# A change to a kernel

A Trainium2 kernel in raw Bass. Each change is traced through the code before it is run; then its result is given, and at the end why.

## The inputs

From the reference program:

~~~python
kernel_name = 'mk_gnn_resnorm_d4_gnn_r16_e4ee1d'
~~~

The reference program's inputs, by name, type and shape:

~~~text
x: float32 [6250, 64]
src: int32 [200000]
dst: int32 [200000]
edge_attr_16: float32 [200000, 16]
edge_attr_8: float32 [200000, 8]
edge_weight: float32 [200000]
L0_gnn_W_rad1: float32 [8, 64]
L0_gnn_b_rad1: float32 [64]
L0_gnn_W_rad2: float32 [64, 64]
L0_gnn_b_rad2: float32 [64]
L0_gnn_W_sph1: float32 [16, 64]
L0_gnn_b_sph1: float32 [64]
L0_gnn_W_sph2: float32 [64, 64]
L0_gnn_b_sph2: float32 [64]
L0_gnn_Wq: float32 [64, 64]
L0_gnn_Wk: float32 [64, 64]
L0_gnn_Wv: float32 [64, 64]
L2_gnn_W1: float32 [32, 68]
L2_gnn_b1: float32 [32]
L2_gnn_W2: float32 [6, 32]
L2_gnn_b2: float32 [6]
L3_gnn_W1: float32 [64, 64]
L3_gnn_b1: float32 [64]
L3_gnn_W2: float32 [64, 64]
L3_gnn_b2: float32 [64]
~~~

## The kernel

This version passes the check below. Parts that the changes do not touch are left out, as marked.

~~~python
import concourse.bass as bass
from concourse import mybir
from contextlib import ExitStack, nullcontext
import numpy as np
F32, BF16, I32, I16, U8 = mybir.dt.float32, mybir.dt.bfloat16, mybir.dt.int32, mybir.dt.int16, mybir.dt.uint8
ALU, ACT, AX = mybir.AluOpType, mybir.ActivationFunctionType, mybir.AxisListType
N_NODES, D = 6250, 64
N_EDGES = 200000
NB = 50
NL = N_NODES // NB
TE = 125
NT = N_EDGES // TE
G = 8
NG = NT // G
# ... lines 15 to 20 left out
HOT = BF16
# ... lines 22 to 42 left out
        sb = lambda name, shape, dt: ctx.enter_context(nc.sbuf_tensor(f"prep_{name}", shape, dt))
        sem = ctx.enter_context(Semaphores(nc))
# ... lines 45 to 109 left out
def sort_edges(nc, io, tbl, key_rows, block_rows, sorted_rows, zeros, zeroed, n_spilled):
    with ExitStack() as ctx:
        sb = lambda name, shape, dt: ctx.enter_context(nc.sbuf_tensor(f"sort_{name}", shape, dt))
        pb = lambda name, shape: ctx.enter_context(nc.psum_tensor(f"sort_{name}", shape, F32))
        sem = ctx.enter_context(Semaphores(nc))
        two = range(2)
        iota_blocks = sb("iota_blocks", [TE, NB], F32)
        tri = sb("tri", [TE, 2, TE], F32)
        before = sb("before", [TE, 2, TE], BF16)
# ... lines 119 to 161 left out
        padded, taken = sem.of_pool_dma("padded"), sem("taken")
        H = G // 2
        N_CONST = 16 * 12
        with nc.Block() as blk:
# ... lines 166 to 243 left out
            def _(pe):
# ... lines 245 to 278 left out
                def prefixes(n):
# ... lines 280 to 282 left out
                    nc.tensor.matmul(ps_f[0:TE, G:2 * G], ones[:], spills[:], start=True, stop=True,
                                     skip_group_check=True).then_inc(prefixed, 1)
# ... lines 285 to 291 left out
            def _(dve):
# ... lines 293 to 315 left out
                STEPS = 12
                def places(g, it, u, done):
                    at = STEPS * g + 2 if done else STEPS * g + 1
# ... lines 319 to 322 left out
                    for j in range(G):
                        last = dve.scalar_tensor_tensor(same[:, j, :], key_row[u][:, j * TE:(j + 1) * TE],
# ... lines 325 to 362 left out
                at = STEPS * NG
# ... lines 364 to 370 left out
def project(nc, tag, x, weights, out, ident, n_out):
    with ExitStack() as ctx:
        sb = lambda name, shape, dt: ctx.enter_context(nc.sbuf_tensor(f"{tag}_{name}", shape, dt))
        pb = lambda name, shape: ctx.enter_context(nc.psum_tensor(f"{tag}_{name}", shape, F32))
        sem = ctx.enter_context(Semaphores(nc))
        two = range(2)
# ... lines 377 to 380 left out
        taken = sem("taken")
# ... lines 382 to 436 left out
        sem = ctx.enter_context(Semaphores(nc))
# ... lines 438 to 461 left out
Q_LOAD = 5
S_LOAD = 2 * Q_LOAD
GROUP = D + 1
MW = 3 * GROUP + 1
N_QUADS = N_RP * QUADS
N_LOADS = N_QUADS // Q_LOAD
def build_graph(nc, sorted_rows, q_parts, kv_parts, iota1, ident16, node_sums, w_all, hot_rows, src_rows, counts,
                counts_t):
    QW, ONES, REST, SUM, KEPT = 2, 2, 4, 5, 6
    RING = 5
    with ExitStack() as ctx:
        sb = lambda name, shape, dt: ctx.enter_context(nc.sbuf_tensor(f"graph_{name}", shape, dt))
        pb = lambda name, shape, dt=F32: ctx.enter_context(nc.psum_tensor(f"graph_{name}", shape, dt))
        sem = ctx.enter_context(Semaphores(nc))
        two = range(2)
# ... lines 477 to 479 left out
        hot = [sb(f"hot{b}", [128, 2, 2, Q_LOAD, 128, 2], BF16) for b in two]
# ... lines 481 to 486 left out
        parts = [sb(f"parts{i}", [128, 4, MW], F32) for i in range(RING)]
# ... lines 488 to 498 left out
        looked, qws, products, alphas, msgs = (sem(n) for n in ("looked", "qws", "products", "alphas", "msgs"))
        lanes_kept, ones_kept, first_rests, rests, summed, added = (
            sem(n) for n in ("lanes_kept", "ones_kept", "first_rests", "rests", "summed", "sums_added"))
        taken, cleared, iota_made = sem("taken"), sem("cleared"), sem("iota_made")
# ... lines 503 to 507 left out
        class Quad:
# ... lines 509 to 518 left out
            def pair(self):
                return self.g // QUADS if self.it is None else 2 * self.it + self.g // QUADS
# ... lines 521 to 526 left out
            def src(self):
                h = self.load % (QUADS // Q_LOAD)
                return slice(h * S_LOAD, (h + 1) * S_LOAD)
        with nc.Block() as blk:
            @blk.sync
            def _(sp):
# ... lines 533 to 548 left out
                def load(x):
                    if x.it is not None or x.load >= 2:
                        sp.wait_ge(qws, x.n - Q_LOAD)
                        sp.sem_inc(taken, 1)
                        sp.wait_ge(ones_kept, x.n - Q_LOAD)
                        sp.sem_inc(taken, 1)
                    sp.dma_start(edges[x.b][:].rearrange("r h s c -> r h (s c)"),
                                 by_slot[x.rows(), :, x.src(), :].rearrange("h r s c -> r h (s c)"))\
                      .then_inc(loaded[x.b], 16)
# ... lines 558 to 571 left out
            def _(pool):
                high = lambda p, i: p[:].bitcast(BF16)[:, :, 2 * i * GROUP + 1:2 * (i + 1) * GROUP:2]
                def first_rest(x, beside):
# ... lines 575 to 578 left out
                    pool.sem_inc(taken, 1)
# ... lines 580 to 583 left out
                def second_rest(x):
                    p = parts[x.g % RING]
                    pool.wait_ge(first_rests, x.n + 1)
                    pool.tensor_tensor(p[:, :, 2 * GROUP:3 * GROUP], p[:, :, GROUP:2 * GROUP], high(p, 1),
                                       ALU.subtract).then_inc(rests, 1)
# ... lines 589 to 602 left out
            def _(act):
                def turn(x):
                    act.wait_ge(turned, x.n + 1)
                    if x.j == 0 and (x.it is not None or x.load >= 2):
                        act.wait_ge(looked, x.n - Q_LOAD)
                        act.wait_ge(stored_s[x.b], 16 * x.loads_before(1))
                    act.activation(hot_t[x.b][:, :, :, x.s, :].rearrange("p e t v d -> p e t (v d)"),
                                   ps_t[x.g % 2][:].rearrange("p e t v d -> p e t (v d)"),
                                   ACT.Copy).then_inc(turned_sb, 1)
                def keep_weights(x):
                    act.activation(w_all[:, x.rows(), x.src()], edges[x.b][:, :, :, W], ACT.Copy)
                def keep_ones(x):
                    if x.it is not None or x.g >= RING:
                        act.wait_ge(summed, x.n - (RING - 1))
                    act.activation(parts[x.g % RING][:, :, D:MW:MW - 1 - D].rearrange("p (t v) c -> p t v c", t=2),
                                   edges[x.b][:, :, x.s, W:W + 2], ACT.Copy).then_inc(ones_kept, 1)
                def keep_counts(x, v):
# ... lines 620 to 623 left out
                    act.activation(st_t[x.b][:, 2 * x.j + v, :, :], ps_c[v][:, 1], ACT.Copy).then_inc(counts_sb, 1)
# ... lines 625 to 638 left out
            def _(pe):
                def transposes(x):
# ... lines 641 to 643 left out
                    for t in two:
                        for v in two:
                            for e in two:
                                last = nc.tensor.transpose(ps_t[x.g % 2][:, e, t, v], hot[x.b][:, e, t, x.j, :, v],
                                                           ident16[:])
                    last.then_inc(turned, 1)
                def count(x):
                    for v in two:
                        if x.it is not None or x.g >= 1:
                            pe.wait_ge(counts_sb, 2 * x.n + (v - 1))
                        for t in two:
                            dst, src = (hot[x.b][:, e, t, x.j, :, v] for e in two)
                            nc.tensor.matmul(ps_c[v][:, 1, t], dst, src, start=True, stop=True, skip_group_check=True)
                            last = nc.tensor.matmul(ps_c[v][:, 0, t], src, dst, start=True, stop=True,
                                                    skip_group_check=True)
                        last.then_inc(counted, 1)
                def look_up(x):
# ... lines 661 to 666 left out
                    for t in two:
# ... lines 668 to 670 left out
                        for v in two:
                            s = 2 * x.sp + v
                            d_t, s_t = (hot_t[x.b][0:NL, e, t, 2 * x.j + v] for e in two)
                            for i in range(3):
                                nc.tensor.matmul(ps_q[:, 2 * t + v], d_t, q[:, i], start=i == 0, stop=i == 2,
                                                 skip_group_check=True)
                            for i in range(3):
                                last = nc.tensor.matmul(ps_kv[u][:, 2 * t + v], s_t, kv_parts[:, s, i], start=i == 0,
                                                        stop=i == 2, skip_group_check=True)
                    last.then_inc(looked, 1)
                def add_up(x):
                    p16 = parts[x.g % RING][:].bitcast(BF16)
                    pe.wait_ge(rests, x.n + 1)
                    if x.sp == 0 and (x.it is not None or x.g >= QUADS):
                        pe.wait_ge(added, x.pair())
# ... lines 686 to 688 left out
                    for t in two:
                        for v in two:
                            last = nc.tensor.matmul(ps_o[:, t, 0:MW], hot[x.b][:, 0, t, x.j, :, v],
                                                    p16[:, 2 * t + v, 1::2], start=False, stop=True,
                                                    skip_group_check=True)
                    last.then_inc(summed, 1)
# ... lines 695 to 709 left out
            def _(dve):
# ... lines 711 to 716 left out
                def one_hots(x):
                    if x.j == 0:
# ... lines 719 to 721 left out
                        dve.wait_ge(lanes_kept, x.load + 1 if x.it is None else
                                    2 * QUADS // Q_LOAD * x.it + (x.load + 1))
                    for e in two:
                        last = dve.tensor_tensor(hot[x.b][:, e, :, x.j], iota2[:].unsqueeze(1).to_broadcast([128, 2, 128, 2]),
                                                 lanes[x.b][:, e, :, x.s].unsqueeze(2).to_broadcast([128, 2, 128, 2]),
                                                 ALU.is_equal)
                    last.then_inc(hots, 1)
                def q_times_w(x):
                    dve.wait_ge(looked, x.n + 1)
# ... lines 731 to 746 left out
                def message(x):
                    dve.wait_ge(alphas, x.n + 1)
                    if x.it is not None or x.g >= RING:
                        dve.wait_ge(summed, x.n - (RING - 1))
                    dve.tensor_tensor(parts[x.g % RING][:, :, 0:D].rearrange("p b (a c) -> p b a c", c=8),
                                      ps_kv[x.g % 2][:, :, D:2 * D].rearrange("p b (a c) -> p b a c", c=8),
                                      alpha[:].rearrange("p (b a) -> p b a", b=4).unsqueeze(3)
                                      .to_broadcast([128, 4, 8, 8]), ALU.mult).then_inc(msgs, 1)
# ... lines 755 to 760 left out
                dve.tensor_copy(iota2[:], iota1[:].unsqueeze(2).to_broadcast([128, 128, 2])).then_inc(iota_made, 1)
# ... lines 762 to 787 left out
def spill_messages(nc, io, sorted_rows, qkv_rows, y_rows, y_sb, n_spilled, ident):
    YW = D + 2
    with ExitStack() as ctx:
        sb = lambda name, shape, dt: ctx.enter_context(nc.sbuf_tensor(f"spill_{name}", shape, dt))
        pb = lambda name, shape, dt=F32: ctx.enter_context(nc.psum_tensor(f"spill_{name}", shape, dt))
        sem = ctx.enter_context(Semaphores(nc))
        edges = sb("edges", [TE, ROW], F32)
        before = sb("before", [TE, TE], F32)
# ... lines 796 to 802 left out
        msg = sb("msg", [TE, YW], F32)
# ... lines 804 to 808 left out
        step, taken, y_in = sem("step"), sem("taken"), sem("y_in")
        with nc.Block() as blk:
            @blk.sync
            def _(sp):
# ... lines 813 to 817 left out
                with sp.Fori(0, n) as t:
                    sp.wait_ge(added, 16 * t)
                    sp.sem_inc(taken, 1)
                    sp.dma_start(edges[:], sorted_rows[bass.ds(N_SLOTS + t * TE, TE), :]).then_inc(loaded, 16)
                sp.wait_ge(added, 16 * n)
                sp.sem_inc(taken, 1)
                sp.dma_start(y_sb, y_rows[0:N_NODES, :].rearrange("(p b) c -> p (b c)", b=NB)).then_inc(y_in, 16)
                sp.wait_ge(y_in, 16)
            @blk.gpsimd
            def _(pool):
# ... lines 828 to 830 left out
                with pool.Fori(0, n) as t:
                    pool.wait_ge(ids, t + 1)
                    pool.sem_inc(taken, 1)
                    pool.indirect_dma_start(out=of_dst[:], out_offset=None, in_=qkv_rows,
                                            in_offset=bass.IndirectOffsetOnAxis(dst_at[:, 0:1], 0)).then_inc(rows, 16)
                    pool.indirect_dma_start(out=of_src[:], out_offset=None, in_=qkv_rows,
                                            in_offset=bass.IndirectOffsetOnAxis(src_at[:, 0:1], 0)).then_inc(rows, 16)
                    pool.wait_ge(ready, t + 1)
                    pool.sem_inc(taken, 1)
# ... lines 840 to 843 left out
            def _(pe):
                n = pe.value_load(n_spilled[0:1, 0:1], min_val=1, max_val=NT + 1)
                with pe.Fori(0, n) as t:
# ... lines 847 to 850 left out
                    nc.tensor.matmul(ps_sum[0:TE, 0:YW], same[:], msg[:], start=True, stop=True).then_inc(summed, 1)
# ... lines 852 to 906 left out
def layer_norm(nc, tag, x, add, scale, tmp, out=None, out_rows=None):
    with ExitStack() as ctx:
        sb = lambda name, shape, dt: ctx.enter_context(nc.sbuf_tensor(f"{tag}_{name}", shape, dt))
# ... lines 910 to 942 left out
def spread(nc, tag, n_passes, matrix, gather, scatter, io, sorted_rows, rows, y_rows, n_spilled,
           ident, xs, parts, sums, y_sb, post_vector, post_scalar, before_vector=None):
    MC = matrix.shape[3]
    HR = NB // 2
    N2 = 24
    DVE_S = 15
    with ExitStack() as ctx:
        sb = lambda name, shape, dt: ctx.enter_context(nc.sbuf_tensor(f"{tag}_{name}", shape, dt))
        pb = lambda name, shape, dt=F32: ctx.enter_context(nc.psum_tensor(f"{tag}_{name}", shape, dt))
        sem = ctx.enter_context(Semaphores(nc))
        two = range(2)
        mat = [[sb(f"mat{u}{h}", [128, HR, MC], matrix.dtype) for h in two] for u in two]
        cast = [[sb(f"cast{u}{h}", [128, HR, MC], BF16) for h in two] for u in two]
        ps = [pb(f"ps{u}", [128, 512]) for u in two]
        edges = sb("edges", [TE, ROW], F32)
        before = sb("before", [TE, TE], F32)
# ... lines 959 to 964 left out
        msg, total = sb("msg", [TE, D], F32), sb("total", [TE, D], F32)
# ... lines 966 to 970 left out
        row_done, row_kept, step, taken = sem("row_done"), sem("row_kept"), sem("step"), sem("taken")
# ... lines 972 to 976 left out
        with nc.Block() as blk:
            @blk.sync
            def _(sp):
# ... lines 980 to 983 left out
                with passes(sp) as k:
                    sp.wait_ge(xs_ready, k + 1)
                    sp.sem_inc(taken, 1)
                    sp.dma_start(rows.rearrange("(p b) d -> p (b d)", b=NB),
                                 xs[:].rearrange("p b d -> p (b d)")).then_inc(table, 16)
                    sp.dma_start(y_rows.rearrange("(p b) c -> p (b c)", b=YB), zeros[:]).then_inc(table, 16)
                    with sp.Fori(0, n) as t:
                        sp.wait_ge(added, (k * n + t) * 16)
                        sp.sem_inc(taken, 1)
                        sp.dma_start(edges[:], sorted_rows[bass.ds(N_SLOTS + t * TE, TE), :]).then_inc(got, 16)
                    sp.wait_ge(added, (k * n + n) * 16)
                    sp.sem_inc(taken, 1)
# ... lines 996 to 999 left out
            def _(pool):
                n = count(pool)
                pool.memset(zeros[:], 0.0).then_inc(cleared, 1)
                with passes(pool) as k:
                    pool.wait_ge(table, 32 * k + 32)
                    pool.sem_inc(taken, 1)
                    with pool.Fori(0, n) as t:
                        pool.wait_ge(ids, k * n + t + 1)
                        pool.sem_inc(taken, 1)
# ... lines 1009 to 1012 left out
                        pool.sem_inc(taken, 1)
# ... lines 1014 to 1017 left out
            def _(act):
                def load(r, u):
                    for h in two:
                        src = matrix[bass.ds(r, 1), :, h * HR:(h + 1) * HR, :] if not isinstance(r, int) else \
                            matrix[r:r + 1, :, h * HR:(h + 1) * HR, :]
                        act.dma_start(mat[u][h][:].rearrange("p s d -> p (s d)"),
                                      src.rearrange("a p s d -> (a p) (s d)")).then_inc(loaded[u][h], 16)
# ... lines 1025 to 1047 left out
            def _(pe):
                n = count(pe)
                pe.sem_inc(row_done, B_ROW)
                with passes(pe) as k:
                    def dst_rows(r2):
                        for u in two:
                            r = 2 * r2 + u
                            pe.wait_ge(row_kept, k * NB + r)
                            for h in two:
                                for by in (cast_a, cast_v):
                                    pe.wait_ge(by, (k * NB + r) * 2 + (h + 1))
                                for s in range(HR):
                                    b = h * HR + s
                                    last = nc.tensor.matmul(ps[u][:, 0:3 * D], cast[u][h][0:NL, s, :],
                                                            parts[:, b].rearrange("p i d -> p (i d)"),
                                                            start=b == 0, stop=b == NB - 1)
                            last.then_inc(row_done, 1)
                    pe.wait_ge(xs_ready, k + 1)
                    pe.sem_inc(taken, 1)
                    with pe.Fori(0, N2 // 2) as r2:
                        dst_rows(r2)
                    with pe.Fori(0, n) as t:
# ... lines 1070 to 1073 left out
                        nc.tensor.matmul(ps_sum[0:TE, 0:D], same[:], msg[:], start=True, stop=True).then_inc(summed, 1)
# ... lines 1075 to 1077 left out
            def _(dve):
# ... lines 1079 to 1090 left out
                with passes(dve) as k:
# ... lines 1092 to 1126 left out
                    with dve.Fori(N2 // 2, N2 + 1) as r2:
# ... lines 1128 to 1134 left out
        self.eng, self.sem, self.k, self.size, self.n = eng, sem, k, size, 0
# ... lines 1136 to 1138 left out
        self.eng.wait_ge(self.sem, self.k * self.size + self.n if self.size else self.n)
def to_parts(link, dve, parts, whole, rest):
    link(dve.tensor_copy(parts[:, :, 0, :], whole[:]))
    link(dve.tensor_tensor(rest[:], whole[:], parts[:, :, 0, :], ALU.subtract))
    link(dve.tensor_copy(parts[:, :, 1, :], rest[:]))
    link(dve.tensor_tensor(parts[:, :, 2, :], rest[:], parts[:, :, 1, :], ALU.subtract))
def wide(col):
# ... lines 1146 to 1152 stand in the diff
    LAM = 0.1
    GAMMA = 1.0 / (2.0 * (1.0 - LAM))
# ... lines 1155 to 1161 stand in the diff
    with ExitStack() as ctx:
        sb = lambda name, shape, dt: ctx.enter_context(nc.sbuf_tensor(f"smooth_{name}", shape, dt))
# ... lines 1164 to 1172 stand in the diff
        z = sb("z", [NL, 2, D], F32)
        sq = sb("sq", [NL, 2, D], F32)
        left = sb("left", [NL, 2, D], F32)
        norm, shrink = sb("norm", [NL, 2], F32), sb("shrink", [NL, 2], F32)
        edges = sb("edges", [TE, ROW], F32)
        before = sb("before", [TE, TE], F32)
        lane_col = sb("lane_col", [TE, 1], F32)
        zeros = sb("zeros", [TE, YB // ZB * D], F32)
        from_at, to = sb("from_at", [TE, 1], I32), sb("to", [TE, 1], I32)
        of_node = sb("of_node", [TE, D], F32)
# ... lines 1183 to 1194 stand in the diff
        summed, ready = sem("summed"), sem("ready")
        table, got, fetched, added, y_in = (sem.of_pool_dma(f"smooth_{n}") for n in ("table", "got", "fetched", "added", "y_in"))
# ... lines 1197 to 1202 stand in the diff
        with nc.Block() as blk:
            @blk.sync
# ... lines 1205 to 1225 stand in the diff
                pool.memset(zeros[:], 0.0).then_inc(cleared, 1)
                pool.wait_ge(cleared, 1)
                for k in range(PASSES):
                    pool.wait_ge(posted, PAIRS * (k + 1))
                    pool.dma_start(rows.rearrange("(p b) d -> p (b d)", b=NB),
                                   xs[:].rearrange("p b d -> p (b d)")).then_inc(table, 16)
                    pool.dma_start(y_rows.rearrange("(p z b) c -> p z (b c)", z=ZB, b=YB // ZB),
                                   zeros[:].unsqueeze(1).to_broadcast([TE, ZB, YB // ZB * D])).then_inc(table, 16)
                    pool.wait_ge(table, 32 * k + 32)
                    with pool.Fori(0, n) as t:
                        m = k * n + t
                        pool.dma_start(edges[:], sorted_rows[bass.ds(N_SLOTS + t * TE, TE), :]).then_inc(got, 16)
                        pool.wait_ge(got, m * 16 + 16)
                        pool.sem_inc(taken, 1)
                        pool.tensor_copy(from_at[:], edges[:, SRC:SRC + 1]).then_inc(ids, 1)
                        pool.wait_ge(ids, m + 1)
                        pool.sem_inc(taken, 1)
                        pool.indirect_dma_start(out=of_node[:], out_offset=None, in_=rows,
                                                in_offset=bass.IndirectOffsetOnAxis(from_at[:, 0:1], 0))\
                            .then_inc(fetched, 16)
                        pool.wait_ge(ready, m + 1)
                        pool.sem_inc(taken, 1)
                        pool.indirect_dma_start(out=y_rows, out_offset=bass.IndirectOffsetOnAxis(to[:, 0:1], 0),
                                                in_=total[:], in_offset=None, compute_op=ALU.add).then_inc(added, 16)
                        pool.wait_ge(added, m * 16 + 16)
                        pool.sem_inc(taken, 1)
                    pool.dma_start(y_sb[:].rearrange("p b d -> p (b d)"),
                                   y_rows[0:N_NODES, :].rearrange("(p b) c -> p (b c)", b=NB)).then_inc(y_in, 16)
                pool.wait_ge(y_in, 16 * PASSES)
            @blk.scalar
            def _(act):
                def chunk(k, p, u, c):
                    g = 5 * u + c
                    row = row_of(k, p, u)
                    number = 2 * N_CHUNKS * p + (k * NB * N_CHUNKS + g)
# ... lines 1261 to 1273 stand in the diff
                        else out[:, 2 * p + u, :]
                    act.activation(to_row, ps_s[u][0:NL, 0:D], ACT.Copy).then_inc(sums_kept, 1)
                def root(k, p):
                    act.wait_ge(normed, k * PAIRS + p + 1)
                    act.activation(norm[:], norm[:], ACT.Sqrt).then_inc(rooted, 1)
# ... lines 1279 to 1293 stand in the diff
                                    keep_sums(k, p - 1, 1)
                            if (u, c) in roots:
                                root(*roots[u, c])
                for k in range(PASSES):
                    pair(k, 0, {(0, 1): (k - 1, PAIRS - 1)} if k > 0 else {})
                    for p in range(1, LATE):
                        pair(k, p, {})
                    with act.Fori(LATE, TWICE) as p:
                        pair(k, p, {(0, 4): (k, p - LATE)})
                    for p in range(TWICE, PAIRS):
                        a = TWICE - LATE + 2 * (p - TWICE)
                        pair(k, p, {(0, 2): (k, a), (1, 2): (k, a + 1)})
                keep_sums(PASSES - 1, PAIRS - 1, 1)
                root(PASSES - 1, PAIRS - 1)
            @blk.tensor
            def _(pe):
                n = spills(pe)
                def look_up(k, p, u, c):
                    g = N_CHUNKS * u + c
                    row = row_of(k, p, u)
# ... lines 1314 to 1340 stand in the diff
                def pair(k, p):
                    for u in two:
                        for c in range(N_CHUNKS):
                            look_up(k, p, u, c)
                            if c >= ADD:
                                add_up(k, p, u, c - ADD)
                            elif u == 1:
                                add_up(k, p, 0, c - ADD + N_CHUNKS)
                            elif not isinstance(p, int) or p > 0:
                                add_up(k, p - 1, 1, c - ADD + N_CHUNKS)
                            elif k > 0:
                                add_up(k - 1, PAIRS - 1, 1, c - ADD + N_CHUNKS)
                for k in range(PASSES):
                    for p in range(LATE):
                        pair(k, p)
                        if p == SPILL_AT:
                            with pe.Fori(0, n) as t:
# ... lines 1358 to 1369 left out
            def _(dve):
# ... lines 1371 to 1378 left out
                dve.sem_inc(posted, PAIRS)
                def post(k, p):
                    b = pair_rows(p)
                    row = lambda a, u: a[:, bass.ds(2 * p + u, 1)] if not isinstance(p, int) else                         a[:, 2 * p + u:2 * p + u + 1]
                    row_x = lambda a, u: row(a, u).rearrange("p a d -> p (a d)")
                    is_last = k == PASSES - 1
                    at = STEPS * PAIRS * k + (LAST_STEPS if is_last else STEPS) * p
                    i = [0]
                    def link(ins):
                        i[0] += 1
                        ins.then_inc(step, 1)
                        dve.wait_ge(step, at + i[0])
# ... lines 1391 to 1395 left out
                    for u in two:
                        last = dve.scalar_tensor_tensor(z[:, u, :], z[:, u, :], row(dinv, u), row_x(x, u), ALU.mult,
# ... lines 1398 to 1405 left out
                    dve.wait_ge(rooted, k * PAIRS + p + 1)
# ... lines 1407 to 1414 left out
                    for u in two:
                        last = dve.scalar_tensor_tensor(row_x(out, u) if is_last else z[:, u, :], z[:, u, :],
# ... lines 1417 to 1422 left out
                    for u in two:
                        last = dve.tensor_scalar(row_x(xs, u), z[:, u, :], row(dinv, u), None, ALU.mult)
                    link(last)
                    yield
                    to_part = lambda j: parts[(k + 1) % 2][:, b, j, :]
                    link(dve.tensor_copy(to_part(0), xs[:, b, :]))
                    yield
                    link(dve.tensor_tensor(left[:], xs[:, b, :], to_part(0), ALU.subtract))
# ... lines 1431 to 1437 left out
                class Beside:
                    def __init__(self, steps):
                        self.steps, self.held = steps, False
                    def go(self, n):
                        while n > 0 and not self.held:
                            self.held = next(self.steps, None) == "root"
                            n -= 1
# ... lines 1445 to 1450 stand in the diff
                        for c in range(N_CHUNKS):
# ... lines 1452 to 1459 stand in the diff
                               .then_inc(rests, 1)
                            beside.go(at_once)
                            if c == 0 and u == 0:
                                ahead.end()
                        if by_row[0] is not by_row[1]:
                            beside.end()
                    by_row[1].end()
                for k in range(PASSES):
                    none = Beside(iter(()))
                    pair(k, 0, (none, none), 0, (), Beside(post(k - 1, PAIRS - 1)) if k > 0 else none)
                    for p in range(1, LATE):
                        pair(k, p, (none, none), 0, (), none)
                        if p == SPILL_AT:
                            with dve.Fori(0, n) as t:
# ... lines 1474 to 1504 left out
def coefficients(nc, io, x, tmp, coeff):
    P, HD2 = 6, 32
    M = N_NODES * D
    with ExitStack() as ctx:
        sb = lambda name, shape, dt=F32: ctx.enter_context(nc.sbuf_tensor(f"coeff_{name}", shape, dt))
        pb = lambda name, shape: ctx.enter_context(nc.psum_tensor(f"coeff_{name}", shape, F32))
        sem = ctx.enter_context(Semaphores(nc))
# ... lines 1512 to 1516 left out
        ps_f, ps_m, ps_v, ps_h = (pb(n, [128, 512]) for n in ("ps_f", "ps_m", "ps_v", "ps_h"))
        ps_c = pb("ps_c", [128, 512])
        loaded, step, product, acted, cleared = (sem(n) for n in ("loaded", "step", "product", "acted", "cleared"))
        with nc.Block() as blk:
            @blk.sync
            def _(sp):
                for dst, src in ((w1, io["L2_gnn_W1"]), (w1t, io["L2_gnn_W1_t"][0:D, :]), (w2t, io["L2_gnn_W2_t"]),
                                 (b1, io["L2_gnn_b1"].rearrange("(p a) -> p a", a=1)),
                                 (b2, io["L2_gnn_b2"].rearrange("(a n) -> a n", a=1).to_broadcast([NL, P]))):
                    sp.dma_start(dst[:], src).then_inc(loaded, 16)
# ... lines 1527 to 1530 left out
            def _(pe):
# ... lines 1532 to 1537 left out
                nc.tensor.matmul(ps_v[0:NL, 0:1], ones[:], sq[:], start=True, stop=True).then_inc(product, 1)
# ... lines 1539 to 1581 left out
def polynomial(nc, shared, x, result, dis, coeff, xs, parts, sums, y_sb, rest, counts_t):
    with ExitStack() as ctx:
        first = ctx.enter_context(Semaphores(nc))("first")
# ... lines 1585 to 1600 left out
def convolve(nc, tag, shared, h, bias, relu, dinv, xs, parts, sums, y_sb, rest, counts):
    with ExitStack() as ctx:
        first = ctx.enter_context(Semaphores(nc))("first")
# ... lines 1604 to 1619 left out
def load_layer3(nc, io, w, bias):
    with ExitStack() as ctx:
        loaded = ctx.enter_context(Semaphores(nc))("w3_loaded")
        with nc.Block() as blk:
            @blk.sync
            def _(sp):
                for i in range(2):
                    sp.dma_start(w[i][:], io[f"L3_gnn_W{i + 1}"]).then_inc(loaded, 16)
                    sp.dma_start(bias[i][:], io[f"L3_gnn_b{i + 1}"].rearrange("(a n) -> a n", a=1)
                                 .to_broadcast([NL, D])).then_inc(loaded, 16)
                sp.wait_ge(loaded, 64)
def build(nc, io, out):
    dram = lambda name, shape, dt: nc.dram_tensor(name, shape, dt, kind="Internal").ap()
# ... lines 1633 to 1636 left out
    hot_rows = dram("hot_rows", [NB, 128, NB, 128], BF16)
    src_rows = dram("src_rows", [NB, 128, NB, 128], HOT)
# ... lines 1639 to 1641 left out
    with ExitStack() as ctx:
        sb = lambda name, shape, dt, c=ctx: c.enter_context(nc.sbuf_tensor(name, shape, dt))
# ... lines 1644 to 1648 left out
        node_sums = sb("node_sums", [NL, NB, D + 2], F32)
        w_all = sb("w_all", [128, NB, NB], F32)
        with ExitStack() as graph:
            q_parts = sb("q_parts", [NL, NB, 3, D], BF16, graph)
            kv_parts = sb("kv_parts", [NL, NB, 3, 2 * D], BF16, graph)
            with ExitStack() as sorting:
# ... lines 1655 to 1658 left out
                with ExitStack() as projecting:
# ... lines 1660 to 1662 left out
                    project(nc, "qkv_of", x, w_qkv[:], qkv, ident, 3 * D)
                    split_qkv(nc, qkv, q_parts, kv_parts, qkv_rows)
                sort_edges(nc, io, tbl, key_rows, block_rows, sorted_rows, zeros, zeroed, n_spilled)
            build_graph(nc, sorted_rows, q_parts, kv_parts, iota1, ident16, node_sums, w_all, hot_rows, src_rows, counts,
                        counts_t)
            y0_rows = dram("y0_rows", [NL * YB, D + 2], F32)
# ... lines 1669 to 1676 stand in the diff
        w3 = [sb(f"w3_{i}", [D, D], F32) for i in range(2)]
        bias3 = [sb(f"bias3_{i}", [NL, D], F32) for i in range(2)]
        rows = dram("rows", [N_NODES, D], F32)
        y_rows = dram("y_rows", [NL * YB, D], F32)
        shared = (io, sorted_rows, rows, y_rows, n_spilled, ident)
        layer_norm(nc, "ln0", x, node_sums[:, :, 0:D], 1.0 / (8.0 ** 0.5 * 32.0), rest)
# ... lines 1683 to 1691 stand in the diff
        layer_norm(nc, "ln2", x, hh[:], 1.0, rest)
        load_layer3(nc, io, w3, bias3)
        project(nc, "conv1_of", x, w3[0][:], hh, ident, D)
        convolve(nc, "conv1", shared, hh, bias3[0], True, dinv3, xs, parts, sums, y_sb, rest, counts)
        project(nc, "conv2_of", hh, w3[1][:], sums, ident, D)
        convolve(nc, "conv2", shared, sums, bias3[1], False, dinv3, xs, parts, hh, y_sb, rest, counts)
        layer_norm(nc, "ln3", x, sums[:], 1.0, rest, out_rows=out)
def kernel(**inputs):
# ... lines 1700 to 1704 left out
    a["dst_cols"], a["src_cols"], a["weight_cols"] = cols(a["dst"]), cols(a["src"]), cols(a.pop("edge_weight"))
# ... lines 1706 to 1714 left out
    io = {n: nc.dram_tensor(f"in_{n}", v.shape, mybir.dt.from_np(v.dtype), kind="ExternalInput").ap()
# ... lines 1716 to 1720 left out
~~~

## The check

Each version is built for the chip and then run in the instruction-level simulator with its race detector on. The run must end, and the outputs must be finite and agree with the reference within bounds. A version can fail by a data race, a semaphore race, a deadlock, NaN or inf, wrong values, a read of memory that it has not written, or a refusal by the build. The simulator fills memory that was never written with NaN and refuses most reads of bytes that still belong to an earlier tile.

## Change 1, to the kernel above

~~~diff
--- before.py
+++ after.py
@@ -1146,7 +1146,8 @@
     return col[:].unsqueeze(2).to_broadcast([NL, NB, D])
 CHUNK = 10
 N_CHUNKS = NB // CHUNK
-HALF = CHUNK // 2
+BY_ACT = 8
+LOADS = ((0, 20), (20, 50))
 def smooth(nc, io, sorted_rows, rows, y_rows, n_spilled, ident, x, out, dinv, xs, parts, y_sb, w_all, hot_rows,
            src_rows):
     PASSES = 3
@@ -1155,7 +1156,7 @@
     assert GAMMA * 2.0 * (1.0 - LAM) == 1.0
     PAIRS = NB // 2
     RING = 5
-    ADD = 2
+    ADD = 3
     SPILL_AT, LATE, TWICE = 1, 3, 23
     assert TWICE - LATE + 2 * (PAIRS - TWICE) == PAIRS - 1
     ZB = 3
@@ -1164,9 +1165,9 @@
         pb = lambda name, shape, dt=F32: ctx.enter_context(nc.psum_tensor(f"smooth_{name}", shape, dt))
         sem = ctx.enter_context(Semaphores(nc))
         two = range(2)
-        hot = [sb(f"hot{c}", [128, HALF, 128, 2], BF16) for c in range(N_CHUNKS)]
-        src = [sb(f"src{c}", [128, CHUNK, 128], HOT) for c in range(N_CHUNKS)]
-        w_rows = sb("w_rows", [128, 2, NB], F32)
+        hot = [[sb(f"hot{u}{i}", [128, (b - a) // 2, 128, 2], BF16) for i, (a, b) in enumerate(LOADS)] for u in two]
+        src = [[sb(f"src{u}{i}", [128, b - a, 128], HOT) for i, (a, b) in enumerate(LOADS)] for u in two]
+        w_rows = [sb(f"w_rows{u}", [128, NB], F32) for u in two]
         msg = [sb(f"msg{c}", [128, CHUNK, D], F32) for c in range(RING)]
         rest = [sb(f"rest{c}", [128, CHUNK, D], F32) for c in range(RING)]
         last_part = [sb(f"last_part{c}", [128, CHUNK, D], BF16) for c in range(RING)]
@@ -1183,12 +1184,14 @@
         same, earlier = sb("same", [TE, TE], F32), sb("earlier", [TE, TE], F32)
         seen, spare = sb("seen", [TE, 1], F32), sb("spare", [TE, 1], F32)
         spilled, total = sb("spilled", [TE, D], F32), sb("total", [TE, D], F32)
-        ps_l = [[pb(f"ps_l{u}{h}", [128, 512]) for h in two] for u in two]
+        ps_a = [pb(f"ps_a{u}", [128, 512]) for u in two]
+        ps_v = [pb(f"ps_v{u}", [128, 512]) for u in two]
         ps_s = [pb(f"ps_s{u}", [128, 512]) for u in two]
         ps_id, ps_sum = pb("ps_id", [128, 512]), pb("ps_sum", [128, 512])
-        hot_in = [sem(f"hot_in{c}") for c in range(N_CHUNKS)]
-        src_in = [sem(f"src_in{c}") for c in range(N_CHUNKS)]
-        looked, scaled, w_kept, firsts, rests = (sem(n) for n in ("looked", "scaled", "w_kept", "firsts", "rests"))
+        hot_in = [[sem(f"hot_in{u}{i}") for i in two] for u in two]
+        src_in = [[sem(f"src_in{u}{i}") for i in two] for u in two]
+        looked_a, looked_v, scaled_a, scaled_v, w_kept, firsts, rests = (
+            sem(n) for n in ("looked_a", "looked_v", "scaled_a", "scaled_v", "w_kept", "firsts", "rests"))
         chunk_done, sums_kept = sem("chunk_done"), sem("sums_kept")
         step, normed, rooted, posted, taken = (sem(n) for n in ("step", "normed", "rooted", "posted", "taken"))
         const, cleared, ids, row_ids, matched = (sem(n) for n in ("const", "cleared", "ids", "row_ids", "matched"))
@@ -1197,6 +1200,7 @@
         first, spill_step = sem("first"), sem("spill_step")
         spills = lambda e: e.value_load(n_spilled[0:1, 0:1], min_val=1, max_val=NT + 1)
         row_of = lambda k, p, u: k * NB + u + 2 * p
+        part_of = lambda b: (0, b) if b < LOADS[0][1] else (1, b - LOADS[1][0])
         STEPS, LAST_STEPS = 15, 10
         pair_rows = lambda p: slice(2 * p, 2 * p + 2) if isinstance(p, int) else bass.ds(2 * p, 2)
         high = lambda a: a[:].bitcast(BF16)[:, :, 1::2]
@@ -1205,21 +1209,24 @@
             def _(sp):
                 sp.dma_start(before[:], io["tri"][0:TE, 0:TE]).then_inc(const, 16)
                 sp.dma_start(lane_col[:], io["lanes"][0:TE, :]).then_inc(const, 16)
-                def load(row, c):
-                    sp.dma_start(src[c][:].rearrange("p s d -> p (s d)"),
-                                 src_rows[row, :, c * CHUNK:(c + 1) * CHUNK, :].rearrange("a p s d -> (a p) (s d)"))\
-                      .then_inc(src_in[c], 16)
-                    sp.dma_start(hot[c][:].rearrange("p j d v -> p (j d v)"),
-                                 hot_rows[row, :, c * CHUNK:(c + 1) * CHUNK, :].rearrange("a p s d -> (a p) (s d)"))\
-                      .then_inc(hot_in[c], 16)
-                for c in range(N_CHUNKS):
-                    load(slice(0, 1), c)
+                def load(row, u, i):
+                    a, b = LOADS[i]
+                    sp.dma_start(src[u][i][:].rearrange("p s d -> p (s d)"),
+                                 src_rows[row, :, a:b, :].rearrange("a p s d -> (a p) (s d)")).then_inc(src_in[u][i], 16)
+                    sp.dma_start(hot[u][i][:].rearrange("p s d v -> p (s d v)"),
+                                 hot_rows[row, :, a:b, :].rearrange("a p s d -> (a p) (s d)")).then_inc(hot_in[u][i], 16)
+                def rows_from(p, k):
+                    for u in two:
+                        for i in two:
+                            sp.wait_ge(chunk_done, 2 * N_CHUNKS * p + (N_CHUNKS * (k * NB + u - 2) + LOADS[i][1] // CHUNK))
+                            sp.sem_inc(taken, 1)
+                            load(bass.ds(2 * p + u, 1), u, i)
+                for u in two:
+                    for i in two:
+                        load(slice(u, u + 1), u, i)
                 for k in range(PASSES):
-                    with sp.Fori(1 if k == 0 else 0, NB) as r:
-                        for c in range(N_CHUNKS):
-                            sp.wait_ge(chunk_done, N_CHUNKS * r + (N_CHUNKS * (k * NB - 1) + c + 1))
-                            sp.sem_inc(taken, 1)
-                            load(bass.ds(r, 1), c)
+                    with sp.Fori(1 if k == 0 else 0, PAIRS) as p:
+                        rows_from(p, k)
             @blk.gpsimd
             def _(pool):
                 n = spills(pool)
@@ -1261,13 +1268,11 @@
                     at = msg[c]
                     if not (k == 0 and isinstance(p, int) and u == 0):
                         act.wait_ge(chunk_done, number - (RING - 1))
-                    for h in two:
-                        act.wait_ge(looked, 2 * number + (h + 1))
-                        for i in range(HALF):
-                            s = h * HALF + i
-                            last = act.activation(at[:, s, :], ps_l[g % 2][h][:, i * D:(i + 1) * D], ACT.Copy,
-                                                  scale=w_rows[:, u, c * CHUNK + s:c * CHUNK + s + 1])
-                        last.then_inc(scaled, 1)
+                    act.wait_ge(looked_a, number + 1)
+                    for i in range(BY_ACT):
+                        last = act.activation(at[:, i, :], ps_a[g % 2][:, i * D:(i + 1) * D], ACT.Copy,
+                                              scale=w_rows[u][:, c * CHUNK + i:c * CHUNK + i + 1])
+                    last.then_inc(scaled_a, 1)
                 def keep_sums(k, p, u):
                     act.wait_ge(chunk_done, N_CHUNKS * row_of(k, p, u) + N_CHUNKS)
                     to_row = out[:, bass.ds(2 * p + u, 1), :].rearrange("p a d -> p (a d)") if not isinstance(p, int) \
@@ -1279,15 +1284,19 @@
                 def pair(k, p, roots):
                     is_first = k == 0 and isinstance(p, int) and p == 0
                     if not is_first:
-                        act.wait_ge(scaled, 4 * N_CHUNKS * p + 2 * k * NB * N_CHUNKS)
-                    act.activation(w_rows[:], w_all[:, pair_rows(p), :], ACT.Copy).then_inc(w_kept, 1)
-                    act.wait_ge(w_kept, k * PAIRS + p + 1)
+                        act.wait_ge(scaled_a, 2 * N_CHUNKS * p + k * NB * N_CHUNKS)
+                        act.wait_ge(scaled_v, 2 * N_CHUNKS * p + k * NB * N_CHUNKS)
+                    for u in two:
+                        w_row = w_all[:, 2 * p + u, :] if isinstance(p, int) else \
+                            w_all[:, bass.ds(2 * p + u, 1), :].rearrange("p a s -> p (a s)")
+                        act.activation(w_rows[u][:], w_row, ACT.Copy).then_inc(w_kept, 1)
+                    act.wait_ge(w_kept, 2 * k * PAIRS + 2 * p + 2)
                     for u in two:
                         for c in range(N_CHUNKS):
                             chunk(k, p, u, c)
-                            if c == 1 and u == 1:
+                            if c == ADD and u == 1:
                                 keep_sums(k, p, 0)
-                            if c == 1 and u == 0 and not is_first:
+                            if c == ADD and u == 0 and not is_first:
                                 if isinstance(p, int) and p == 0:
                                     keep_sums(k - 1, PAIRS - 1, 1)
                                 else:
@@ -1314,27 +1323,31 @@
                     number = N_CHUNKS * row + c
                     if isinstance(p, int) and p == 0 and u == 0:
                         pe.wait_ge(posted, k * PAIRS + (c + 1) * CHUNK // 2)
-                    pe.wait_ge(src_in[c], 16 * row + 16)
-                    for h in two:
+                    if c * CHUNK in (LOADS[0][0], LOADS[1][0]):
+                        pe.wait_ge(src_in[u][part_of(c * CHUNK)[0]], 16 * PAIRS * k + 16 * p + 16)
+                    for ps, first, end, scaled, looked in ((ps_v, BY_ACT, CHUNK, scaled_v, looked_v),
+                                                           (ps_a, 0, BY_ACT, scaled_a, looked_a)):
                         if not (isinstance(number, int) and number < 2):
-                            pe.wait_ge(scaled, 2 * number + (h - 3))
-                        for i in range(HALF):
-                            b = h * HALF + i
+                            pe.wait_ge(scaled, number - 1)
+                        for i in range(first, end):
+                            t, at = part_of(c * CHUNK + i)
                             for j in range(3):
-                                last = nc.tensor.matmul(ps_l[g % 2][h][:, i * D:(i + 1) * D], src[c][0:NL, b, :],
-                                                        parts[k % 2][:, c * CHUNK + b, j, :], start=j == 0,
-                                                        stop=j == 2, skip_group_check=True)
+                                last = nc.tensor.matmul(ps[g % 2][:, (i - first) * D:(i - first + 1) * D],
+                                                        src[u][t][0:NL, at, :], parts[k % 2][:, c * CHUNK + i, j, :],
+                                                        start=j == 0, stop=j == 2, skip_group_check=True)
                         last.then_inc(looked, 1)
                 def add_up(k, p, u, c):
                     row = row_of(k, p, u)
                     number = N_CHUNKS * row + c
-                    pe.wait_ge(hot_in[c], 16 * row + 16)
+                    if c * CHUNK in (LOADS[0][0], LOADS[1][0]):
+                        pe.wait_ge(hot_in[u][part_of(c * CHUNK)[0]], 16 * PAIRS * k + 16 * p + 16)
                     pe.wait_ge(rests, number + 1)
                     if c == 0 and not (isinstance(row, int) and row < 2):
                         pe.wait_ge(sums_kept, row - 1)
                     for i in range(CHUNK):
+                        t, at = part_of(c * CHUNK + i)
                         for j, part in enumerate((high(msg[c]), high(rest[c]), last_part[c][:])):
-                            last = nc.tensor.matmul(ps_s[u][:, 0:D], hot[c][:, i // 2, :, i % 2], part[:, i, :],
+                            last = nc.tensor.matmul(ps_s[u][:, 0:D], hot[u][t][:, at // 2, :, at % 2], part[:, i, :],
                                                     start=c == 0 and i == 0 and j == 0,
                                                     stop=c == N_CHUNKS - 1 and i == CHUNK - 1 and j == 2)
                     last.then_inc(chunk_done, 1)
@@ -1445,6 +1458,17 @@
                     def end(self):
                         for _ in self.steps:
                             pass
+                def scale(k, p, u, c):
+                    number = N_CHUNKS * row_of(k, p, u) + c
+                    dve.wait_ge(looked_v, number + 1)
+                    if c == 0:
+                        dve.wait_ge(w_kept, row_of(k, p, u) + 1)
+                    if not (isinstance(number, int) and number < RING):
+                        dve.wait_ge(chunk_done, number - (RING - 1))
+                    dve.tensor_tensor(msg[c][:, BY_ACT:CHUNK, :],
+                                      ps_v[(u * N_CHUNKS + c) % 2][:, 0:(CHUNK - BY_ACT) * D].rearrange("p (s d) -> p s d", d=D),
+                                      w_rows[u][:, c * CHUNK + BY_ACT:(c + 1) * CHUNK].unsqueeze(2)
+                                      .to_broadcast([128, CHUNK - BY_ACT, D]), ALU.mult).then_inc(scaled_v, 1)
                 def pair(k, p, by_row, at_once, let_go, ahead):
                     for u in two:
                         beside = by_row[u]
@@ -1452,8 +1476,13 @@
                             number = N_CHUNKS * row_of(k, p, u) + c
                             if (u, c) in let_go:
                                 beside.held = False
-                            dve.wait_ge(scaled, 2 * number + 2)
+                            if u == 0 and c == 0:
+                                scale(k, p, 0, 0)
+                            dve.wait_ge(scaled_a, number + 1)
+                            dve.wait_ge(scaled_v, number + 1)
                             dve.tensor_tensor(rest[c][:], msg[c][:], high(msg[c]), ALU.subtract).then_inc(firsts, 1)
+                            if c + 1 < N_CHUNKS or u == 0:
+                                scale(k, p, u + (c + 1) // N_CHUNKS, (c + 1) % N_CHUNKS)
                             beside.go(at_once)
                             dve.wait_ge(firsts, number + 1)
                             dve.tensor_tensor(last_part[c][:], rest[c][:], high(rest[c]), ALU.subtract)\
@@ -1669,8 +1698,12 @@
             y0 = sb("y0", [NL, NB * (D + 2)], F32, graph)
             spill_messages(nc, io, sorted_rows, qkv_rows, y0_rows, y0[:], n_spilled, ident)
             collect(nc, node_sums, y0[:])
-        full = [sb(name, [NL, NB, D], F32) for name in ("hh", "xs", "sums", "y_sb", "rest")]
-        hh, xs, sums, y_sb, rest = full
+        hh = node_sums[:, :, 0:D]
+        xs, y_sb = [sb(name, [NL, NB, D], F32) for name in ("xs", "y_sb")]
+        both = sb("sums_rest", [NL, 2, NB, D], F32)
+        sums, rest = both[:, 0], both[:, 1]
+        parts2 = both[:].rearrange("p a b d -> p (a b d)").bitcast(BF16)[:, 0:NB * 3 * D]\
+            .rearrange("p (b i d) -> p b i d", i=3, d=D)
         parts = sb("parts", [NL, NB, 3, D], BF16)
         dinv1, dis2, dinv3 = (sb(name, [NL, NB], F32) for name in ("dinv1", "dis2", "dinv3"))
         coeff = sb("coeff", [NL, 6], F32)
@@ -1683,9 +1716,7 @@
         scale_of_degree(nc, "dinv1", node_sums[:, :, D], 1.0, dinv1)
         scale_of_degree(nc, "dis2", node_sums[:, :, D + 1], 0.0, dis2)
         scale_of_degree(nc, "dinv3", node_sums[:, :, D + 1], 1.0, dinv3)
-        with ExitStack() as smoothing:
-            parts2 = sb("parts2", [NL, NB, 3, D], BF16, smoothing)
-            smooth(nc, *shared, x, hh, dinv1, xs, (parts, parts2), y_sb, w_all, hot_rows, src_rows)
+        smooth(nc, *shared, x, hh, dinv1, xs, (parts, parts2), y_sb, w_all, hot_rows, src_rows)
         layer_norm(nc, "ln1", x, hh[:], 1.0, rest)
         coefficients(nc, io, x, rest, coeff)
         polynomial(nc, shared, x, hh, dis2, coeff, xs, parts, sums, y_sb, rest, counts_t)
~~~

### Trace

1. The diff, hunk by hunk.
   - Constants: HALF goes; BY_ACT=8 and LOADS=((0,20),(20,50)) come; ADD goes from 2 to 3.
   - Tiles: `hot[u][i]` and `src[u][i]` are split by row parity and load, and `w_rows` becomes two tiles.
   - PSUM: four `ps_l` become two `ps_a` and two `ps_v`.
   - Semaphores: `hot_in`/`src_in` are indexed [u][i]; `looked` and `scaled` each split into _a and _v.
   - SP: four loads per pair of rows, gated by `chunk_done`.
   - ACT: eight scaled blocks per chunk, two `w_kept` increments per pair, `keep_sums` moved from c==1 to c==ADD.
   - PE: look-up order is v then a, with load waits only at c=0 and c=2.
   - DVE: new `scale`, issued one chunk ahead.
   - build: `hh` is a view of `node_sums`; `sums`, `rest` and `parts2` share `both`.

2. PSUM. Before there were 4+2+2=8 banks; after there are 2+2+2+2=8. `ps_a` takes 8*64=512 fp32, exactly one 2 KiB bank, and `ps_v` takes 128 columns. One TensorE matmul covers 64 columns, within a bank. Each inner group of three finishes before the next starts, so a cleared bit loses no partial sum. This closes.

3. SBUF. `hot` goes from 5*5*256*2=12800 B to 2*25*256*2=25600 B, and `src` from 12800 to 25600 at two bytes. That is +25600. A separate `hh` (50*64*4=12800) and `parts2` (50*3*64*2=19200) go, so the smoothing peak falls by 6400 B.

4. Do the aliases overwrite live data? `parts2` covers 9600 bf16 of `both`, which is all of `sums` and half of `rest`. The ln0 call uses `rest` before smoothing, and the smooth call receives neither `sums` nor `rest`. `hh` overwrites columns 0:64 of `node_sums` after ln0 read them; the degree columns D and D+1 are read before smoothing and lie outside `hh`. Some helper bodies that receive the strided `hh` are left out, so nothing more can be decided about them.

5. SP loads. For k=0, p=1, u=0, i=0 the wait is `chunk_done >= 10 + (5*(-2)+2) = 2`: row 0 chunks 0 and 1, blocks 0..19, are done. For i=1 it is 5, all of row 0. For k=1, p=0, u=1, i=1 it is 5*(50-1)+5=250, row 49 complete. Since `add_up` follows the look-up of the same chunk in PE order, `src` is free too. PE waits `16*PAIRS*k+16*p+16`; each of the eight semaphores gets one load per pair, so k=0, p=0 gives 16 and k=1, p=0 gives 416. Chunk 2 starts block 20, so waits at c=0 and c=2 cover both loads. Consecutive loads on one semaphore are separated by a whole pair. This is sound.

6. `w_rows`. Pair p waits for both scaled counts at 10p+250k, all earlier chunks, before overwriting. DVE waits `w_kept >= row+1`; row 0 needs 1 and row 1 needs 2, matching the increments in ACT order. The fp32 tensors have broadcast shape [128,2,64]; VectorE may read one input from PSUM, and only `ps_v` is there. No fault here.

7. The steady ring. For number 7, c=2, ACT and DVE both wait `chunk_done >= 3`, so chunk 2, the last user of `msg[2]`, is complete. ACT writes blocks 0..7 and DVE blocks 8..9, and the subtraction waits both counts at 8. `look_up` of 7 waits scaled >= 6, so chunk 5, the previous user of that PSUM parity, is scaled. DVE issues scale(7) before rests(6); it needs only looked_v(7) and chunk_done 3. PE issues add_up(4) after look_up(7), so there is no cycle in the middle.

8. Moving `keep_sums` with ADD=3. At u=1, c=2 PE issues add_up(p,0,4), completing row u=0. ACT keeps it after chunk (1,3). At u=0, c=2 PE completes the previous pair's row u=1, and ACT keeps it after chunk (0,3). Then PE's add_up(0,0) at c=3 needs sums_kept >= row-1, which rows through p-1,u=0 already give. Inside a pass this runs.

9. Do the `root` positions still follow the moved `keep_sums`? In the middle of a pass, root (0,4) concerns pair p-3, kept long before. At p=24, (0,2) gives a=20+2=22 and (1,2) gives 23; row u=1 of pair 23 was kept at (0,3) of p=24, before (1,2). Those are ordered.

10. The first trip of pass k=1 is different: `pair(k, 0, {(0, 1): (k - 1, PAIRS - 1)} if k > 0 else {})` is unchanged. ACT therefore issues chunk(1,0,0,0), chunk(1,0,0,1), then root(0,24), which waits `normed >= 0*25+24+1 = 25`. The sum of row 49 is kept by `keep_sums(k - 1, PAIRS - 1, 1)`, now after chunk (0,3), later in ACT's stream. Before the change that copy came at c==1, directly ahead of the root test in the same iteration.

11. Can `normed` reach 25 without that copy? It is pair 24's norm from post(0,24), which DVE runs at `if c == 0 and u == 0: ahead.end()`. The pair's norm takes in both rows, and row 49's sum reaches SBUF `out` only through `act.activation(to_row, ps_s[u]...)` in `keep_sums`. The post's opening waits are among left-out lines, but a norm of that row depends on this copy.

12. Could another engine release it? PE can finish add_up(0,24,1,4) at c=2: the look-ups of c=0..2 need posted at most 25+15=40, and post(0,0..23) with the initial 25 gives 49. So `chunk_done` reaches 250, but only ACT issues the copy, and ACT's queue is strict FIFO. ACT stands at normed >= 25; DVE stands in post(0,24) for row 49's sum; PE later stands at posted >= 50 for c=4. The cycle is ACT root -> DVE post -> ACT keep_sums, the same on every schedule.

13. Forecast. Load counts, PSUM reuse, aliases and the new DVE multiply hold on the printed lines. The certain fault is the stop at the start of the second smoothing pass, where root of pair 24 precedes the copy its norm needs. The strided `hh` view is a lesser, undecided build risk. A deadlock is expected.

Verdict before the run: it deadlocks (chance of passing: 4 in 100).

### Result

The version deadlocked.

~~~text
DeadlockException: Deadlock detected!
simulate(): machine quiescent with 12 timeline(s) still parked — deadlock:
  Core 0: DVE waits for ACT, ACT waits for DVE.
  The program has branches, so an instruction said to be still to come may never run.
  Core 0: DVE is stuck at I-21460 (TensorTensor, kernel.py:1405): sums_kept (Sem179) is 49 and must be >= 50. ACT I-11155 (Activation, kernel.py:1280) would add 1, but comes 19 instructions after I-11133, where ACT is stuck; 24 more instructions would add to it.
  Core 0: ACT is stuck at I-11133 (Activation, kernel.py:1283): normed (Sem180) is 24 and must be >= 25. DVE I-21471 (EventSemaphore, just before kernel.py:1420) would add 1, but comes 6 instructions after I-21460, where DVE is stuck; 12 more instructions would add to it.
  Core 0: SP is stuck at I-10145 (EventSemaphore, just before kernel.py:1214): chunk
~~~

## Trying a fix

Step 10 of the trace found it. ACT's `normed` >= 25 is the root at `(0, 1)`; DVE's `sums_kept` >= 50 needs `keep_sums(k - 1, PAIRS - 1, 1)`, which moved to `c == ADD`. The root must move behind that copy. The message is cut inside SP's line.

~~~diff
--- before.py
+++ after.py
@@ -1305,5 +1305,5 @@
                                 root(*roots[u, c])
                 for k in range(PASSES):
-                    pair(k, 0, {(0, 1): (k - 1, PAIRS - 1)} if k > 0 else {})
+                    pair(k, 0, {(0, ADD): (k - 1, PAIRS - 1)} if k > 0 else {})
                     for p in range(1, LATE):
                         pair(k, p, {})
~~~

At `(0, 3)` the copy precedes the root. ACT reaches it: number 253 needs both scaled counts at 252, and DVE issues `scale` of chunks 0 and 1 before `ahead.end()`. PE needs `posted` 45 there and 50 only at chunk 4, after the root. No count or space changes. The remaining risk is a later fault that the stop hid, such as the strided `hh` view or left-out lines. Chance of passing: 88 in 100.

The patched version passed the check.

The pass confirms the order and shows no second fault behind the stop; the patched version was not run on a chip. The patch cures the fault and takes back no part of the change: it moves only the root, and the post whose norm the root needs already waits for the copy. "The root must move behind that copy" is too strong: by the printed lines, the copy could instead return to `c == 1`.

## Why change 1 failed

The deciding rule comes from the code and the message: an engine must issue the step that releases another engine before its own wait for that engine's answer. The Trainium skill's PSUM page adds that ScalarE's queue is strict FIFO. Before the change both steps stood at c == 1, with the copy tested first. The cycle consists of semaphore waits on two engines, so a chip would hang too (not run).

The trace in hindsight. The forecast was right, and steps 10 to 12 decided it. Step 11 rested on left-out opening lines of `post`. The message settles it: DVE does wait on `sums_kept` there, so the fault is a stop and not an unordered read. The doubt about the strided `hh`, left open in step 4 and named a build risk in step 13, is also settled, since this version was built and simulated; the patched version's pass shows that its values agree within bounds as well.

To carry over. When a pipeline offset such as `ADD` moves a producing step within an engine's stream, check every consumer placed by a literal index in that stream, above all the special first trip of a later pass. Here the root's wait had to stay behind the `keep_sums` that feeds it.
